# A change to a kernel

A Trainium2 kernel in raw Bass. Each change is traced through the code before it is run; then its result is given, and at the end why.

## The inputs

From the reference program:

~~~python
kernel_name = 'mk_decoder_postln_d1_seqx_r8_d5aff5'
~~~

The reference program's inputs, by name, type and shape:

~~~text
x: float32 [64, 64, 256]
ctx_2048: float32 [64, 64, 256]
mask_1xSxS2_ff0: float32 [1, 64, 64]
L0_attn_qkv: float32 [256, 768]
L0_attn_o_proj: float32 [256, 256]
L0_attn_gamma: float32 [256]
L0_attn_beta: float32 [256]
L0_xattn_Wq: float32 [256, 2048]
L0_xattn_bq: float32 [2048]
L0_xattn_Wk: float32 [256, 512]
L0_xattn_bk: float32 [512]
L0_xattn_Wv: float32 [256, 512]
L0_xattn_bv: float32 [512]
L0_xattn_Wo: float32 [2048, 256]
L0_xattn_qn_w: float32 [128]
L0_xattn_kn_w: float32 [128]
L0_ffn_gate_w: float32 [64, 256]
L0_ffn_gu_w: float32 [64, 128, 256]
L0_ffn_dp_w: float32 [64, 256, 64]
L0_ffn_sh_gate_w: float32 [64, 256]
L0_ffn_sh_up_w: float32 [64, 256]
L0_ffn_sh_down_w: float32 [256, 64]
L0_ffn_sh_gate1_w: float32 [1, 256]
~~~

## The kernel

This version passes the check below. Parts that the changes do not touch are left out, as marked.

~~~python
from collections import namedtuple
from contextlib import ExitStack
import concourse.bass as bass
from concourse import mybir
F32 = mybir.dt.float32
F32R = mybir.dt.float32r
BF16 = mybir.dt.bfloat16
I32 = mybir.dt.int32
U32 = mybir.dt.uint32
ALU = mybir.AluOpType
ACT = mybir.ActivationFunctionType
AX = mybir.AxisListType
P = 128
B, S, D = 64, 64, 256
C = D // P
# ... lines 16 to 20 left out
EXPERTS, INNER, TOP_K = 64, 64, 8
EPAIRS = EXPERTS // 2 + 1
GROUP = 3
GROUPS = EPAIRS // GROUP
# ... lines 25 to 36 left out
SHARED_STEPS = N // (2 * P)
SPARSE_STEPS = (N * TOP_K // P + EXPERTS) // 2
STEPS = SHARED_STEPS + SPARSE_STEPS
GU_W = EPAIRS * 512 + 256
DP_W = 2 * EPAIRS * D
# ... lines 42 to 50 left out
def decoder(nc, x, ctx, mask, qkv, o_proj, gamma, beta, wq, bq, wk, bk, wv, bv, wo, qn_w, kn_w, router, gate_up,
# ... lines 52 to 68 left out
    with ExitStack() as place:
        dp = place.enter_context(nc.sbuf_tensor("dp", [P, DP_W], F32))
# ... lines 71 to 75 left out
    attention_phase(nc, attention, x, ctx, mask, qkv, o_proj, gamma, beta, wq, bq, wk, bk, wv, bv, wo, qn_w, kn_w,
                    router, x1_d, slot_d, row_d, meta_d, place_d, first_d, bound_d, count, jump, gate_up, down, gu, dp,
# ... lines 78 to 82 left out
    expert_phase(nc, expert, combine, out, slot_d, row_d, meta_d, y_d, shared_d, place_d, first_d, bound_d, count, jump, w8, gu, dp,
# ... lines 84 to 109 left out
def attention_phase(nc, sig, x, ctx, mask, qkv, o_proj, gamma, beta, wq, bq, wk, bk, wv, bv, wo, qn_w, kn_w, router,
                    x1_d, slot_d, row_d, meta_d, place_d, first_d, bound_d, count, jump, gate_up, down, gu, dp,
                    places, rows, slot_of, weights, scattered, xrow):
    with ExitStack() as stack:
        def sb(name, shape, dt=F32):
            return stack.enter_context(nc.sbuf_tensor(name, shape, dt))
# ... lines 116 to 139 left out
        with nc.sbuf_tensor("wo_stage", [P, HEADS * D], F32) as wo_stage:
# ... lines 141 to 197 left out
        before = sb("before", [P, P], BF16)
# ... lines 199 to 217 left out
        def bank(name, n):
            return stack.enter_context(nc.psum_tensor(name, [P, n, 512], F32))
        bank_a, bank_b, bank_c, bank_d, bank_e = bank("bank_a", 2), bank("bank_b", 1), bank("bank_c", 2), \
            bank("bank_d", 2), bank("bank_e", 1)
# ... lines 222 to 260 left out
        def _(sp):
            def load_x(t):
                sp.wait_ge(sig["x_hat"], t)
                sp.dma_start(x_in[:, :], x[bass.ts(t, P), :]).then_inc(sig["x_loaded"], 16)
            def load_ctx(t):
                wait_alone(sp, sig["ctx_lo"], t, sig["sp_held"])
                sp.dma_start(ctx_in[:, :, :], ctx[:, :, bass.ts(t, P)]).then_inc(sig["ctx_loaded"], 16)
            def load_x_residual(t):
                sp.wait_ge(sig["h1_done"], t)
                sp.dma_start(x_res[:, :], x[bass.ts(t, P), :]).then_inc(sig["x_res_loaded"], 16)
            def load_x1_residual(t):
                wait_alone(sp, sig["x1_stored"], 16 * t + 16, sig["sp_held"])
                sp.wait_ge(sig["h2_done"], t)
                sp.dma_start(x1_res[:, :], x1_d[bass.ts(t, P), :]).then_inc(sig["x1_res_loaded"], 16)
            def store_x1(t):
                sp.wait_ge(sig["x1_normed"], t + 1)
                sp.dma_start(x1_d[bass.ts(t, P), :], x1[:, :]).then_inc(sig["x1_stored"], 16)
            def store_row(tile):
# ... lines 279 to 283 left out
                sp.dma_start(row_d[bass.ts(t, P), :], xrow[slot][:, :])\
                    .then_inc(sig[f"row_stored{slot}"], 16)
            def store_meta(t):
                wait_alone(sp, sig["slots_kept"], t + 1, sig["sp_held"])
                sp.wait_ge(sig["route_w"], t + 1)
                sp.dma_start(meta_d[bass.ts(t, P), :], meta[:, :]).then_inc(sig["meta_stored"], 16)
            def load_down():
# ... lines 291 to 295 left out
                own = dp[0:INNER, :].rearrange("p (g a h n) -> p g a h n", g=GROUPS, a=GROUP, h=2)
                for g in range(GROUPS):
                    for h in range(2):
                        sp.dma_start(own[:, g, :, h, :],
                                     down[g, h * INNER:(h + 1) * INNER, :].rearrange("p (a n) -> p a n", a=GROUP))\
                          .then_inc(weights["dp_in"], 16)
                sp.dma_start(dp[INNER:P, 8 * D:9 * D], down[GROUPS - 1, 0:INNER, 2 * D:3 * D])\
# ... lines 303 to 320 left out
            def clear(t):
# ... lines 322 to 325 left out
                elif pages_left:
                    rows = slot_d[bass.ds(FAR_ROW + (t - FAR_FROM) * (FAR_CHUNK * P), FAR_CHUNK * P), :]
# ... lines 328 to 381 left out
        def _(pool):
# ... lines 383 to 465 left out
            def scatter(tile, k):
# ... lines 467 to 472 left out
                nc.gpsimd.indirect_dma_start(
                    out=slot_d[:, :],
                    out_offset=bass.IndirectOffsetOnAxis(ap=xrow[slot][:, SLOT8 + k:SLOT8 + k + 1].bitcast(U32), axis=0),
# ... lines 476 to 497 left out
        def _(pe):
            def transpose_in(target, source):
                for c in range(C):
                    last = nc.tensor.transpose(target[:, c * P:(c + 1) * P], source[:, c * P:(c + 1) * P],
                                               identity[:, :])
                return last
            def product(target, left, right):
                for n, (a, b) in enumerate(PASSES):
                    for c in range(C):
                        last = nc.tensor.matmul(target, left[a][:, c, :], right(b, c), start=(n == 0 and c == 0),
                                                stop=(n == len(PASSES) - 1 and c == C - 1))
                return last
# ... lines 510 to 520 left out
            def self_transpose(t):
                pe.wait_ge(sig["qk_copied"], t + 1)
                pe.wait_ge(sig["v_copied"], t + 1)
                for c in range(2 * C):
                    last = nc.tensor.transpose(bank_a[:, 0, c * P:(c + 1) * P], qk[:, c * P:(c + 1) * P],
                                               identity[:, :])
                last.then_inc(sig["qk_transposed"], 1)
            def self_score(t):
                pe.wait_ge(sig["qkt_copied"], t + 1)
                for c in range(C):
                    last = nc.tensor.matmul(bank_a[:, 1, 0:P], qkt[:, c, :], qkt[:, C + c, :], start=(c == 0),
                                            stop=(c == C - 1))
                last.then_inc(sig["self_scored"], 1)
# ... lines 534 to 537 left out
            def self_attend(t):
                pe.wait_ge(sig["self_pt_copied"], t + 1)
                for c in range(C):
                    last = nc.tensor.matmul(bank_b[:, 0, c * P:(c + 1) * P], v[:, c * P:(c + 1) * P], p1t[:, :],
                                            start=True, stop=True)
                last.then_inc(sig["self_out"], 1)
            def self_output(t):
# ... lines 545 to 547 left out
                for c in range(C):
                    last = nc.tensor.matmul(bank_b[:, 0, 0:D], o1t[:, c, :], o_w[:, c, :], start=(c == 0),
                                            stop=(c == C - 1))
                last.then_inc(sig["self_proj"], 1)
# ... lines 552 to 578 left out
            def query_transpose(t, n):
# ... lines 580 to 585 left out
                for h in range(half):
                    last = nc.tensor.transpose(bank_c[:, h // 4, (h % 4) * P:(h % 4 + 1) * P], q2s[:, n * half + h, :],
                                               identity[:, :])
                last.then_inc(sig["q_transposed"], 1)
            def key_transpose(t):
# ... lines 591 to 595 left out
                for g in range(KV):
                    last = nc.tensor.transpose(bank_e[:, 0, g * P:(g + 1) * P], k2s[:, g, :], identity[:, :])
                last.then_inc(sig["k_transposed"], 1)
            def cross_score(t):
                pe.wait_ge(sig["kt_copied"], t + 1)
                pe.wait_ge(sig["qt_copied"], 2 * t + 2)
                for n in range(2):
                    for p in range(PAIRS):
                        last = nc.tensor.matmul(bank_c[:, n, p * S:(p + 1) * S],
                                                q2t[:, n, 2 * p:2 * p + 2, :].rearrange("p h s -> p (h s)"),
                                                k2t[:, p // 2, n * S:(n + 1) * S], start=True, stop=True)
                    last.then_inc(sig["scored"], 1)
            def cross_probs_transpose(t):
                pe.wait_ge(sig["cross_probs"], t + 1)
                pe.wait_ge(sig["h2_done"], t)
                for p in range(PAIRS):
                    last = nc.tensor.transpose(bank_d[:, p // 4, (p % 4) * P:(p % 4 + 1) * P],
                                               s2[:, p, :, :].rearrange("p a b -> p (a b)"), identity[:, :])
                last.then_inc(sig["cross_pt"], 1)
            def cross_attend(t, m):
# ... lines 616 to 620 left out
                for g in range(2 * m, 2 * m + 2):
                    for n in range(2):
                        last = nc.tensor.matmul(bank_d[:, n, (g % 2) * 256:(g % 2 + 1) * 256],
                                                v2[n * S:(n + 1) * S, g, :], p2t[n * S:(n + 1) * S, 2 * g:2 * g + 2, :],
                                                start=True, stop=True)
                last.then_inc(sig["cross_out"], 1)
            def cross_output(t):
# ... lines 628 to 630 left out
                for n, (a, b) in enumerate(PASSES):
                    for h in range(HEADS):
                        last = nc.tensor.matmul(bank_d[:, 0, 0:D], o2t[a][:, h, :], wo_w[b][:, h, :],
                                                start=(n == 0 and h == 0),
                                                stop=(n == len(PASSES) - 1 and h == HEADS - 1))
                last.then_inc(sig["cross_proj"], 1)
# ... lines 637 to 642 left out
            def route_score(t):
                pe.wait_ge(sig["x2t_copied"], t + 1)
                for c in range(C):
                    last = nc.tensor.matmul(bank_r[:, 0:EXPERTS + 1], x2t[:, c, :], router_w[:, c, :],
                                            start=(c == 0), stop=(c == C - 1))
                last.then_inc(sig["routed"], 1)
# ... lines 649 to 685 left out
        def _(act):
            def copy(done, target, source, start, count):
                act.wait_ge(sig[start], count)
                nc.scalar.activation(target, source, ACT.Copy).then_inc(sig[done], 1)
# ... lines 690 to 728 left out
            def copy_keys(t):
# ... lines 730 to 732 left out
                nc.scalar.activation(flat(k2t[:, :, :]), bank_e[:, 0, :], ACT.Copy, scale=key_scale[:, :])\
# ... lines 734 to 788 left out
        def _(dve):
# ... lines 790 to 1041 left out
            def table_depth():
# ... lines 1043 to 1049 left out
                nc.vector.tensor_scalar(scaled, expert, float(INNER), None, ALU.mult)\
# ... lines 1051 to 1053 left out
                nc.vector.tensor_scalar(by_pair, pair, -float(2 * INNER * GROUP - 1), None, ALU.mult)\
                    .then_inc(sig["row_found"], 1)
                nc.vector.tensor_scalar(by_group, group, float(2 * INNER * GROUP - GROUP), None, ALU.mult)\
# ... lines 1057 to 1061 left out
                nc.vector.scalar_tensor_tensor(rowi[:, :, 1], expert, float(INNER * GROUP), by_group,
                                               ALU.mult, ALU.add).then_inc(sig["depth"], 1)
            def table_rows():
# ... lines 1065 to 1069 left out
                nc.vector.scalar_tensor_tensor(place_of[:, :, 0], pair, 512.0 - 2 * INNER, scaled,
# ... lines 1071 to 1120 left out
                at(c, bias_keys)
                at(c, query_square, 1)
                at(c, query_norm)
                at(c, key_square)
                at(d, cross_out_low, 0)
            def ahead(i):
                if i == 0:
                    dve.wait_ge(sig["causal_made"], 1)
                elif i == 2:
                    dve.wait_ge(sig["small_loaded"], 16 * SMALL)
                    nc.vector.tensor_tensor(qn_c[:, :], qn_c[:, :], kn_c[:, :], ALU.mult)\
                        .then_inc(sig["key_scale_a"], 1)
                    dve.wait_ge(sig["key_scale_a"], 1)
                    nc.vector.tensor_scalar_mul(key_scale[:, :], qn_c[:, :], float(HD) ** -0.5)\
                        .then_inc(sig["key_scale"], 1)
            pipeline(dve, step, ahead=ahead, middle=mid_way)
            for make in (table_counts, table_whole, table_tiles):
                make()
            for k in range(6):
                table_scan(k)
            table_opened()
            for c in range(3):
                table_find(c)
            for make in (table_depth, table_rows, table_starts):
                make()
COMBINE_SIGNALS = """
shared_in rows_in0 rows_in1 rows_in2 rows_in3 rows_in4 weighed gathered chained stats moments var rstd normed constants4
 out_stored0 out_stored1 out_stored2 out_stored3
""".split()
EXPERT_SIGNALS = """
slots_in metas_in
identity_zeroed3 identity_made3 numbered
slots_numbered slots_open
x_in0 x_in1 x_in2 x_in3 x_in4 x_in5 x_in6 x_in7
x_turned x_copied gate_up_done silu_done gated inner_turned inner_copied y_ready y_copied
row_matched row_named row_bounded
y_stored0 y_stored1 y_stored2 y_stored3 y_scattered0 y_scattered1 y_scattered2 y_scattered3
slots_as_float w_matched w_kept w_summed
""".split()
def expert_phase(nc, sig, end, out, slot_d, row_d, meta_d, y_d, shared_d, place_d, first_d, bound_d, count, jump, w8, gu, dp,
                 places, rows, slot_of, weights, scattered, down):
    with ExitStack() as stack:
        def sb(name, shape, dt=F32):
            return stack.enter_context(nc.sbuf_tensor(name, shape, dt))
        LOADS = 5
        BY_PE = 4
        BY_DVE = TOP_K - BY_PE
        results = [sb(f"results{n}", [P, TOP_K, D]) for n in range(LOADS)]
        weighed = [sb(f"weighed{n}", [P, BY_PE, D]) for n in range(3)]
        total = [sb(f"total{n}", [P, D]) for n in range(4)]
        result = [sb(f"result{n}", [P, D]) for n in range(4)]
        sb("down_home_rest", [P, DP_W - (LOADS * TOP_K + 3 * BY_PE + 8) * D])
        shared_late = sb("shared_late", [P, TILES - 2 * KEPT, D])
        sb("gate_up_home_rest", [P, GU_W - (TILES - 2 * KEPT) * D])
        sb("tables_home", [P, 4 * TILE_ROWS + 6 * SPARSE_STEPS])
        stat = sb("stat", [P, 2, 6])
        mv = sb("mv", [P, 4, 2])
        ve = sb("ve", [P, 4])
        rs = sb("rs", [P, 4])
        minus_half = sb("minus_half4", [P, 1])
        identity = sb("identity3", [P, P])
        x_in = [sb(f"x_rows{n}", [P, 2, XW]) for n in range(8)]
        xt = [sb(f"x_turned{n}", [P, 2, C, P]) for n in range(2)]
        silu = [sb(f"silu{n}", [P, 2, INNER]) for n in range(2)]
        inter = [sb(f"inter{n}", [P, 2, INNER]) for n in range(2)]
        inter_t = [sb(f"inter_t{n}", [P, P]) for n in range(2)]
        y = [sb(f"y{n}", [P, 2, D]) for n in range(4)]
        beyond = sb("outside", [P, 2 * SPARSE_STEPS], U32)
        part = sb("part", [P, 1])
        column = sb("column", [P, TOP_K])
        match = [sb(f"match{n}", [P, 2, TOP_K]) for n in range(2)]
        matched = [sb(f"matched{n}", [P, 2]) for n in range(2)]
        named = [sb(f"named{n}", [P, 2], U32) for n in range(2)]
        target = [sb(f"target{n}", [P, 2], U32) for n in range(8)]
        slots = sb("slots", [P, TILES, TOP_K], U32)
        slots_f = slots[:, :, :].bitcast(F32)
        metas = sb("metas", [P, TILES // 2, 2 * EXPERTS])
        shared_kept = sb("shared_kept", [P, 2 * KEPT, D])
        w_match = sb("w_match", [P, TOP_K, EXPERTS])
        def bank(name, n):
            return stack.enter_context(nc.psum_tensor(name, [P, n, 512], F32))
        with nc.psum_tensor("bank_s", [P, 4, 512], F32) as bank_s:
            pass
        bank_x, bank_g, bank_i, bank_y = bank("bank_x", 2), bank("bank_g", 2), bank("bank_i", 2), bank("bank_y", 2)
        later = SHARED_STEPS - SHARED_FIRST
        order = [("shared", k) for k in range(SHARED_FIRST)]
        for n in range(SPARSE_STEPS):
            order.append(("sparse", n))
            if n % 11 == 10 and n // 11 < later:
                order.append(("shared", SHARED_FIRST + n // 11))
        META_STEPS, META_TILES = (4, 16, 60, 88), TILES // 4
        steps_of = {step: s for s, step in enumerate(order)}
        def sparse(s):
            return order[s][0] == "sparse"
        def number(s):
            return order[s][1]
        def stays(s):
            return not sparse(s) and number(s) < KEPT
        def y_free(s):
            while s >= 0 and stays(s):
                s -= 4
            if s < 0:
                return None
            uses = sum(order[k][0] == order[s][0] and not stays(k) for k in range(s % 4, s + 1, 4))
            if sparse(s):
                return sig[f"y_scattered{s % 4}"], 32 * uses
            return sig[f"y_stored{s % 4}"], 16 * uses
        def results_loaded(t):
            return end[f"rows_in{t % LOADS}"], 16 * (t // LOADS + 1)
        def rows_loaded(s):
            return sig[f"x_in{s % 8}"], sum(48 if sparse(k) else 16 for k in range(s % 8, s + 1, 8))
        block = stack.enter_context(nc.Block())
        @block.sync
        def _(sp):
            def store_shared(s):
                k = number(s)
                sp.wait_ge(sig["y_copied"], s + 1)
                sp.dma_start(shared_d[2 * P * k:2 * P * (k + 1), :].rearrange("(j p) d -> p j d", p=P),
                             y[s % 4][:, :, :]).then_inc(sig[f"y_stored{s % 4}"], 16)
            def free_rows(s):
                if s >= 8:
                    sp.wait_ge(sig["x_turned"], s - 7)
                    if sparse(s):
                        sp.wait_ge(sig["y_ready"], s - 7)
                    if sparse(s - 8):
                        sp.wait_ge(sig["row_named"], number(s - 8) + 1)
                    else:
                        sp.wait_ge(sig["y_copied"], s - 7)
            def load_shared(s):
                k = number(s)
                free_rows(s)
                sp.dma_start(x_in[s % 8][:, :, :],
                             row_d[2 * P * k:2 * P * (k + 1), :].rearrange("(j p) d -> p j d", p=P))\
                  .then_inc(sig[f"x_in{s % 8}"], 16)
            regs = [sp.alloc_register(f"row_reg{n}") for n in range(4)]
            down_rows = down.rearrange("g p (a n) -> (g p a) n", a=GROUP)
            def load_sparse(s):
                free_rows(s)
                i = 2 * 2 * number(s)
                sp.reg_load(regs, rows[0:1, i:i + 4])
                done = sig[f"x_in{s % 8}"]
                for j in range(2):
                    at = sp.snap(regs[2 * j], min_val=1, max_val=SLOT_ROWS - P)
                    sp.dma_start(x_in[s % 8][:, j, :], slot_d[bass.ds(at, P), :]).then_inc(done, 16)
                at = sp.snap(regs[3], min_val=0, max_val=(GROUPS * P - INNER) * GROUP + GROUP - 1)
                sp.dma_start(dp[INNER:P, s % 8 * D:(s % 8 + 1) * D], down_rows[bass.ds(at, INNER, GROUP), :])\
                  .then_inc(done, 16)
            def load(s):
                if not sparse(s):
                    load_shared(s)
                    return
                if number(s) == 0:
                    sp.wait_ge(weights["tables_in"], 48)
                    for slot in range(2):
                        sp.wait_ge(scattered[slot], 16 * TOP_K * (TILES // 2))
                load_sparse(s)
            for s in range(8):
                load(s)
            for s in range(STEPS):
                if not sparse(s) and not stays(s):
                    store_shared(s)
                if s + 8 < STEPS:
                    load(s + 8)
                if s in META_STEPS:
                    t = META_STEPS.index(s) * META_TILES
                    rows_of = slice(t * P, (t + META_TILES) * P)
                    home = t % (2 * META_TILES)
                    if t >= 2 * META_TILES:
                        sp.wait_ge(sig["w_summed"], t - META_TILES)
                    sp.dma_start(metas[:, home:home + META_TILES, :], meta_d[rows_of, :].rearrange("(t p) e -> p t e", p=P))\
# ... lines 1291 to 1293 left out
            for n in range(4):
                sp.wait_ge(sig[f"y_stored{n}"], 16 * sum(not sparse(s) and not stays(s) for s in range(n, STEPS, 4)))
            sp.wait_ge(sig["gate_up_done"], STEPS)
            for t in range(2 * KEPT, TILES, SHARED_LOAD):
                sp.dma_start(shared_late[:, t - 2 * KEPT:t - 2 * KEPT + SHARED_LOAD, :],
                             shared_d[t * P:(t + SHARED_LOAD) * P, :].rearrange("(t p) d -> p t d", p=P))\
                  .then_inc(end["shared_in"], 16)
            sp.wait_ge(sig["y_ready"], STEPS)
            for n in range(4):
                sp.wait_ge(sig[f"y_scattered{n}"], 32 * sum(sparse(s) for s in range(n, STEPS, 4)))
            def load_results(t):
                if t >= LOADS:
                    sp.wait_ge(end["chained"], BY_DVE * (t - LOADS + 1))
                    sp.wait_ge(end["gathered"], t - LOADS + 1)
                sp.dma_start(results[t % LOADS][:, 0:TOP_K, :].rearrange("p k d -> p (k d)"),
                             y_d[t * P * COLS:(t + 1) * P * COLS, :].rearrange("(p k) d -> p (k d)", k=COLS))\
                  .then_inc(end[f"rows_in{t % LOADS}"], 16)
            for t in range(TILES):
                load_results(t)
        @block.gpsimd
        def _(pool):
            nc.gpsimd.memset(identity[:, :], 0.0).then_inc(sig["identity_zeroed3"], 1)
            pool.wait_ge(sig["identity_zeroed3"], 1)
            nc.gpsimd.affine_select(out=identity[:, :], in_=identity[:, :], compare_op=ALU.not_equal, fill=1.0,
                                    base=0, pattern=[[-1, P]], channel_multiplier=1).then_inc(sig["identity_made3"], 1)
            nc.gpsimd.memset(minus_half[:, :], -0.5).then_inc(end["constants4"], 1)
            def fill(out, pattern, base, step):
                nc.gpsimd.iota(out, pattern, base=base, channel_multiplier=step,
                               allow_small_or_imprecise_dtypes=True).then_inc(sig["numbered"], 1)
            fill(part[:, :], [[0, 1]], 0, 1)
            fill(column[:, :], [[1, TOP_K]], 0, 0)
            def scatter(s):
                n = number(s)
                pool.wait_ge(sig["y_copied"], s + 1)
                pool.wait_ge(sig["row_bounded"], n + 1)
                for j in range(2):
                    nc.gpsimd.indirect_dma_start(
                        out=y_d[:, :],
                        out_offset=bass.IndirectOffsetOnAxis(ap=target[n % 8][:, j:j + 1], axis=0),
                        in_=y[s % 4][:, j, :], in_offset=None, bounds_check=N * COLS - 1, oob_is_err=False)\
                        .then_inc(sig[f"y_scattered{s % 4}"], 16)
            for s in range(STEPS):
                if sparse(s):
                    scatter(s)
            for n in range(4):
                pool.wait_ge(sig[f"y_scattered{n}"], 32 * sum(sparse(s) for s in range(n, STEPS, 4)))
            def root(t):
                pool.wait_ge(end["var"], t + 1)
                nc.gpsimd.tensor_tensor(rs[:, t % 4:t % 4 + 1], ve[:, t % 4:t % 4 + 1], minus_half[:, :], ALU.pow)\
                    .then_inc(end["rstd"], 1)
            pool.wait_ge(end["constants4"], 1)
            for t in range(TILES):
                root(t)
        @block.tensor
        def _(pe):
            regs = [[pe.alloc_register(f"place_reg{n}_{m}") for m in range(3)] for n in range(3)]
            held = {}
            shared_at = (EPAIRS - 1) * 512, EXPERTS * D
            def load_places(s):
                i = 2 * 2 * number(s)
                own = regs[s % 3]
                pe.reg_load(own, places[0:1, i:i + 3])
                held[s] = (pe.snap(own[0], min_val=0, max_val=shared_at[0]),
                           pe.snap(own[1], min_val=0, max_val=shared_at[1]),
                           pe.snap(own[2], min_val=0, max_val=shared_at[0]))
            def turn_x(s):
                pe.wait_ge(*rows_loaded(s))
                if s >= 2:
                    pe.wait_ge(sig["x_copied"], s - 1)
                for j in range(2):
                    for c in range(C):
                        mm = nc.tensor.transpose(bank_x[:, s % 2, (2 * j + c) * P:(2 * j + c + 1) * P],
                                                 x_in[s % 8][:, j, c * P:(c + 1) * P], identity[:, :])
                mm.then_inc(sig["x_turned"], 1)
            def gate_and_up(s):
                if s == 0:
                    pe.wait_ge(weights["gu_in"], 16 * GROUPS)
                if sparse(s):
                    if number(s) == 0:
                        pe.wait_ge(weights["tables_in"], 48)
                    load_places(s)
                pe.wait_ge(sig["x_copied"], s + 1)
                if s >= 2:
                    pe.wait_ge(sig["gated"], s - 1)
                for j in range(2):
                    first = held[s][2 * j] if sparse(s) else shared_at[0]
                    for c in range(C):
                        w = gu[:, bass.ds(first + c * P, 512)].rearrange("p (w x) -> p w x", w=2)[:, :, 0:INNER]
                        mm = nc.tensor.matmul(bank_g[:, s % 2, j * P:(j + 1) * P], xt[s % 2][:, j, c, :], w,
                                              start=(c == 0), stop=(c == C - 1))
                mm.then_inc(sig["gate_up_done"], 1)
            def turn_inner(s):
                pe.wait_ge(sig["gated"], s + 1)
                if s >= 2:
                    pe.wait_ge(sig["inner_copied"], s - 1)
                nc.tensor.transpose(bank_i[:, s % 2, 0:P], inter[s % 2][:, :, :].rearrange("p j x -> p (j x)"),
                                    identity[:, :]).then_inc(sig["inner_turned"], 1)
            def project(s):
# ... lines 1392 to 1404 stand in the diff
                if s < STEPS:
                    turn_x(s)
                if 0 <= s - 1 < STEPS:
                    gate_and_up(s - 1)
                if 0 <= s - 2 < STEPS:
                    turn_inner(s - 2)
                if 0 <= s - 3 < STEPS:
                    project(s - 3)
            def gather(t):
                pe.wait_ge(*results_loaded(t))
                if t >= 4:
                    pe.wait_ge(end["chained"], BY_DVE * (t - 4) + 1)
                sums = bank_s[:, t % 4, 0:D]
                if t == 2 * KEPT:
                    pe.wait_ge(end["shared_in"], 16 * (TILES - 2 * KEPT) // SHARED_LOAD)
                shared = shared_kept[:, t, :] if t < 2 * KEPT else shared_late[:, t - 2 * KEPT, :]
                nc.tensor.matmul(sums, identity[:, :], shared, start=True, stop=False)
                for n in range(BY_PE):
                    pe.wait_ge(end["weighed"], BY_PE * t + n + 1)
                    mm = nc.tensor.matmul(sums, identity[:, :], weighed[t % 3][:, n, :], start=False,
                                          stop=(n == BY_PE - 1))
                mm.then_inc(end["gathered"], 1)
            for t in range(TILES):
                gather(t)
        @block.scalar
        def _(act):
            def copy_x(s):
                act.wait_ge(sig["x_turned"], s + 1)
                if s >= 2:
                    act.wait_ge(sig["gate_up_done"], s - 1)
                nc.scalar.activation(xt[s % 2][:, :, :, :].rearrange("p j c n -> p (j c n)"), bank_x[:, s % 2, :],
                                     ACT.Copy).then_inc(sig["x_copied"], 1)
            def gate(s):
                act.wait_ge(sig["gate_up_done"], s + 1)
                if s >= 2:
                    act.wait_ge(sig["gated"], s - 1)
                nc.scalar.activation(silu[s % 2][:, :, :],
                                     bank_g[:, s % 2, 0:2 * P].rearrange("p (j x) -> p j x", j=2)[:, :, 0:INNER],
                                     ACT.Silu).then_inc(sig["silu_done"], 1)
            def copy_inner(s):
                act.wait_ge(sig["inner_turned"], s + 1)
                if s >= 2:
                    act.wait_ge(sig["y_ready"], s - 1)
                nc.scalar.activation(inter_t[s % 2][:, :], bank_i[:, s % 2, 0:P], ACT.Copy)\
                    .then_inc(sig["inner_copied"], 1)
            for s in range(STEPS + 2):
                if s < STEPS:
                    copy_x(s)
                if 0 <= s - 1 < STEPS:
                    gate(s - 1)
                if 0 <= s - 2 < STEPS:
                    copy_inner(s - 2)
            def weigh(t):
                act.wait_ge(*results_loaded(t))
                if t >= 3:
                    act.wait_ge(end["gathered"], t - 2)
                for n in range(BY_PE):
                    nc.scalar.activation(weighed[t % 3][:, n, :], results[t % LOADS][:, BY_DVE + n, :], ACT.Copy,
                                         scale=w8[:, t, BY_DVE + n:BY_DVE + n + 1]).then_inc(end["weighed"], 1)
            def store(t):
                act.wait_ge(end["normed"], t + 1)
                act.dma_start(out[bass.ts(t, P), :], result[t % 4][:, :]).then_inc(end[f"out_stored{t % 4}"], 16)
            act.wait_ge(sig["w_summed"], TILES)
            for t in range(TILES + 4):
                if t < TILES:
                    weigh(t)
                if t >= 4:
                    store(t - 4)
            for n in range(4):
                act.wait_ge(end[f"out_stored{n}"], 16 * (TILES // 4))
        @block.vector
        def _(dve):
            def table_slots():
                dve.wait_ge(sig["numbered"], 2)
                dve.wait_ge(weights["tables_in"], 48)
                nc.vector.tensor_scalar(slot_of[:, 0, :], slot_of[:, 0, :], part[:, :], None, ALU.add)\
                    .then_inc(sig["slots_numbered"], 1)
                nc.vector.tensor_scalar(slot_of[:, 1, :], slot_of[:, 1, :], part[:, :], None, ALU.is_le)\
                    .then_inc(sig["slots_open"], 1)
                nc.vector.tensor_scalar(slot_of[:, 2, :], slot_of[:, 2, :], part[:, :], None, ALU.is_gt)\
                    .then_inc(sig["slots_open"], 1)
                dve.wait_ge(sig["slots_open"], 2)
                nc.vector.tensor_tensor(slot_of[:, 1, :], slot_of[:, 1, :], slot_of[:, 2, :], ALU.max)\
                    .then_inc(sig["slots_open"], 1)
                dve.wait_ge(sig["slots_open"], 3)
                nc.vector.tensor_scalar(beyond[:, :], slot_of[:, 1, :], float(1 << 20), None, ALU.mult)\
                    .then_inc(sig["slots_open"], 1)
            def match_row(s):
                n = number(s)
                dve.wait_ge(*rows_loaded(s))
                if n == 0:
                    dve.wait_ge(sig["slots_numbered"], 1)
                if n >= 2:
                    dve.wait_ge(sig["row_named"], n - 1)
                for j in range(2):
                    nc.vector.scalar_tensor_tensor(match[n % 2][:, j, :], x_in[s % 8][:, j, SLOT8:SLOT8 + TOP_K].bitcast(U32),
                                                   slot_of[:, 0, 2 * n + j:2 * n + j + 1], column[:, :], ALU.is_equal,
                                                   ALU.mult, accum_out=matched[n % 2][:, j:j + 1])\
                        .then_inc(sig["row_matched"], 1)
            def name_row(s):
                n = number(s)
                dve.wait_ge(sig["row_matched"], 2 * n + 2)
                nc.vector.tensor_tensor(named[n % 2][:, :], matched[n % 2][:, :], x_in[s % 8][:, :, TOK], ALU.add)\
                    .then_inc(sig["row_named"], 1)
            def bound_row(s):
                n = number(s)
                dve.wait_ge(sig["row_named"], n + 1)
                if n == 0:
                    dve.wait_ge(sig["slots_open"], 4)
                if n >= 8:
                    dve.wait_ge(*y_free(steps_of["sparse", n - 8]))
                nc.vector.scalar_tensor_tensor(target[n % 8][:, :], named[n % 2][:, :], 0xFFFF,
                                               beyond[:, 2 * n:2 * n + 2], ALU.bitwise_and, ALU.bitwise_or)\
                    .then_inc(sig["row_bounded"], 1)
            def gate_inner(s):
                dve.wait_ge(sig["silu_done"], s + 1)
                if s >= 2:
                    dve.wait_ge(sig["inner_turned"], s - 1)
                nc.vector.tensor_tensor(inter[s % 2][:, :, :], silu[s % 2][:, :, :],
                                        bank_g[:, s % 2, 0:2 * P].rearrange("p (j x) -> p j x", j=2)[:, :, INNER:],
                                        ALU.mult).then_inc(sig["gated"], 1)
            def copy_y(s):
                dve.wait_ge(sig["y_ready"], s + 1)
# ... lines 1528 to 1539 stand in the diff
            def find_weights(n):
                t, stage = n // 3, n % 3
                if n % (3 * META_TILES) == 0:
                    part_of = n // (3 * META_TILES)
                    dve.wait_ge(sig["metas_in"], 16 * (part_of + 1))
                    dve.wait_ge(sig["slots_in"], 16 * (part_of + 1))
                    own = slice(t, t + META_TILES)
                    nc.vector.tensor_copy(slots_f[:, own, :], slots[:, own, :]).then_inc(sig["slots_as_float"], 1)
                    dve.wait_ge(sig["slots_as_float"], part_of + 1)
                wide = [P, TOP_K, EXPERTS]
                if stage == 0:
                    nc.vector.tensor_tensor(w_match[:, :, :], metas[:, t % (2 * META_TILES), 0:EXPERTS].unsqueeze(1).to_broadcast(wide),
                                            slots_f[:, t, :].unsqueeze(2).to_broadcast(wide), ALU.is_equal)\
                        .then_inc(sig["w_matched"], 1)
                elif stage == 1:
                    dve.wait_ge(sig["w_matched"], t + 1)
                    nc.vector.tensor_tensor(w_match[:, :, :], w_match[:, :, :],
                                            metas[:, t % (2 * META_TILES), EXPERTS:].unsqueeze(1).to_broadcast(wide), ALU.mult)\
                        .then_inc(sig["w_kept"], 1)
# ... lines 1559 to 1576 stand in the diff
                if now and 0 <= n < 3 * TILES:
                    find_weights(n)
            def chain(t, k):
                if k == 0:
                    dve.wait_ge(end["gathered"], t + 1)
                    if t >= 4:
                        dve.wait_ge(end["normed"], t - 3)
                else:
                    dve.wait_ge(end["chained"], BY_DVE * t + k)
                nc.vector.scalar_tensor_tensor(total[t % 4][:, :], results[t % LOADS][:, k, :], w8[:, t, k:k + 1],
                                               total[t % 4][:, :] if k else bank_s[:, t % 4, 0:D], ALU.mult, ALU.add)\
                    .then_inc(end["chained"], 1)
            def stats(t):
                dve.wait_ge(end["chained"], BY_DVE * (t + 1))
                nc.vector.bn_stats(stat[:, t % 2, :], total[t % 4][:, :]).then_inc(end["stats"], 1)
            def moments(t):
                dve.wait_ge(end["stats"], t + 1)
                nc.vector.bn_aggr(mv[:, t % 4, :], stat[:, t % 2, :]).then_inc(end["moments"], 1)
            def spread(t):
                dve.wait_ge(end["moments"], t + 1)
                nc.vector.tensor_scalar_add(ve[:, t % 4:t % 4 + 1], mv[:, t % 4, 1:2], LN_EPS).then_inc(end["var"], 1)
            def norm(t):
                dve.wait_ge(end["rstd"], t + 1)
                if t >= 4:
                    dve.wait_ge(end[f"out_stored{t % 4}"], 16 * (t // 4))
                nc.vector.tensor_scalar(result[t % 4][:, :], total[t % 4][:, :], mv[:, t % 4, 0:1],
                                        rs[:, t % 4:t % 4 + 1], ALU.subtract, ALU.mult).then_inc(end["normed"], 1)
            dve.wait_ge(sig["w_summed"], TILES)
            for t in range(TILES + 2):
                for k in range(BY_DVE):
                    if t < TILES:
                        chain(t, k)
                    if 0 <= t - 1 < TILES:
                        if k == 0:
                            stats(t - 1)
                        elif k == 1:
                            moments(t - 1)
                        elif k == 2:
                            spread(t - 1)
                    if k == 2 and 0 <= t - 2 < TILES:
                        norm(t - 2)
def kernel(**inputs):
    import numpy as np
    import concourse.bacc as bacc
    from concourse.bass_utils import run_bass_kernel_spmd
    def of(name):
        return np.asarray(inputs[name])
    gu = np.zeros((2 * EPAIRS, 2, INNER, D), np.float32)
    gu[:EXPERTS] = of("L0_ffn_gu_w").reshape(EXPERTS, 2, INNER, D)
    gu[EXPERTS, 0] = of("L0_ffn_sh_gate_w")
    gu[EXPERTS, 1] = of("L0_ffn_sh_up_w")
    gu = gu.reshape(GROUPS, GROUP, 2, 2, INNER, C, P).transpose(0, 6, 1, 3, 5, 2, 4)
    dp = np.zeros((2 * EPAIRS, D, INNER), np.float32)
    dp[:EXPERTS] = of("L0_ffn_dp_w")
    dp[EXPERTS] = of("L0_ffn_sh_down_w")
    dp = dp.reshape(GROUPS, GROUP, 2, D, INNER).transpose(0, 2, 4, 1, 3)
    router = np.zeros((D, EXPERTS + 1), np.float32)
    router[:, :EXPERTS] = of("L0_ffn_gate_w").T
    router[:, EXPERTS] = of("L0_ffn_sh_gate1_w")[0]
    arrays = {
        "x": of("x").reshape(N, D), "ctx": of("ctx_2048").reshape(N, C, P).transpose(2, 1, 0),
        "mask": of("mask_1xSxS2_ff0").reshape(S, S),
        "qkv": of("L0_attn_qkv"), "o_proj": of("L0_attn_o_proj"), "gamma": of("L0_attn_gamma"),
        "beta": of("L0_attn_beta"), "wq": of("L0_xattn_Wq"), "bq": of("L0_xattn_bq"), "wk": of("L0_xattn_Wk"),
        "bk": of("L0_xattn_bk"), "wv": of("L0_xattn_Wv"), "bv": of("L0_xattn_bv"), "wo": of("L0_xattn_Wo"),
        "qn_w": of("L0_xattn_qn_w"), "kn_w": of("L0_xattn_kn_w"), "router": router,
        "gate_up": gu.reshape(GROUPS, P, GROUP * 4 * P), "down": dp.reshape(GROUPS, P, GROUP * D),
    }
    arrays = {f"in_{name}": np.ascontiguousarray(a) for name, a in arrays.items()}
    nc = bacc.Bacc("TRN2", target_bir_lowering=False, num_devices=1)
    args = [nc.dram_tensor(name, a.shape, mybir.dt.from_np(a.dtype), kind="ExternalInput").ap()
            for name, a in arrays.items()]
    out = nc.dram_tensor("out", [N, D], F32, kind="ExternalOutput").ap()
    decoder(nc, *args, out)
    result = run_bass_kernel_spmd(nc, [arrays], core_ids=[0])
    return result.results[0]["out"].reshape(B, S, D)
~~~

## The check

Each version is built for the chip and then run in the instruction-level simulator with its race detector on. The run must end, and the outputs must be finite and agree with the reference within bounds. A version can fail by a data race, a semaphore race, a deadlock, NaN or inf, wrong values, a read of memory that it has not written, or a refusal by the build. The simulator fills memory that was never written with NaN and refuses most reads of bytes that still belong to an earlier tile. The race detector takes semaphore waits and drains, with what follows from them, as order. Queue order serves between TensorE's matmuls and transposes, except in the row-tile case below; on another engine it does not order a compute instruction's write after an earlier compute instruction's read, whatever the distance. It also counts as data races, when nothing orders them, two engines on one PSUM bank and 32-partition quadrant, reads included; two matmuls from different row tiles of one tiling mode into one bank and quadrant; and two Pool instructions in which different Q7 cores both read or both write the same 16 partitions, the cores being counted from each operand's start partition. A wait on an engine's compute instruction covers its earlier compute instructions. Most reads of SBUF or PSUM bytes last written under another tensor's name are refused, padding included.

## Change 1, to the kernel above

~~~diff
--- before.py
+++ after.py
@@ -1392,13 +1392,13 @@
                 if s == 0:
                     pe.wait_ge(weights["dp_in"], 16 * (2 * GROUPS + 1))
                 pe.wait_ge(sig["inner_copied"], s + 1)
-                if s >= 1:
-                    pe.wait_ge(sig["y_copied"], s)
+                if s >= 2:
+                    pe.wait_ge(sig["y_copied"], s - 1)
                 own = held[s][1] if sparse(s) else shared_at[1]
                 ring = s % 8 if sparse(s) else 8
-                nc.tensor.matmul(bank_y[:, 0, 0:D], inter_t[s % 2][0:INNER, :], dp[0:INNER, bass.ds(own, D)],
+                nc.tensor.matmul(bank_y[:, s % 2, 0:D], inter_t[s % 2][0:INNER, :], dp[0:INNER, bass.ds(own, D)],
                                  start=True, stop=True)
-                nc.tensor.matmul(bank_y[:, 1, 0:D], inter_t[s % 2][INNER:P, :], dp[INNER:P, ring * D:(ring + 1) * D],
+                nc.tensor.matmul(bank_y[:, s % 2, D:2 * D], inter_t[s % 2][INNER:P, :], dp[INNER:P, ring * D:(ring + 1) * D],
                                  start=True, stop=True).then_inc(sig["y_ready"], 1)
             pe.wait_ge(sig["identity_made3"], 1)
             for s in range(STEPS + 3):
@@ -1528,12 +1528,12 @@
                 if s >= 4 and not stays(s) and y_free(s - 4):
                     dve.wait_ge(*y_free(s - 4))
                 if sparse(s):
-                    nc.vector.tensor_copy(y[s % 4][:, :, :], bank_y[:, :, 0:D])\
+                    nc.vector.tensor_copy(y[s % 4][:, :, :].rearrange("p j d -> p (j d)"), bank_y[:, s % 2, :])\
                         .then_inc(sig["y_copied"], 1)
                     return
                 home = shared_kept[:, 2 * number(s):2 * number(s) + 2, :] if stays(s) else y[s % 4]
                 for j in range(2):
-                    last = nc.vector.scalar_tensor_tensor(home[:, j, :], bank_y[:, j, 0:D],
+                    last = nc.vector.scalar_tensor_tensor(home[:, j, :], bank_y[:, s % 2, j * D:(j + 1) * D],
                                                           x_in[s % 8][:, j, GATE:GATE + 1], x_in[s % 8][:, j, 0:D],
                                                           ALU.mult, ALU.add)
                 last.then_inc(sig["y_copied"], 1)
@@ -1559,18 +1559,18 @@
                 else:
                     dve.wait_ge(sig["w_kept"], t + 1)
                     nc.vector.tensor_reduce(w8[:, t, :], w_match[:, :, :], AX.X, ALU.add).then_inc(sig["w_summed"], 1)
-            for s in range(STEPS + 3):
+            for s in range(STEPS + 4):
                 now = s < STEPS and sparse(s)
                 if now and number(s) == 0:
                     table_slots()
                 if now:
                     match_row(s)
+                if 0 <= s - 4 < STEPS:
+                    copy_y(s - 4)
                 if 0 <= s - 1 < STEPS:
                     gate_inner(s - 1)
                 if now:
                     name_row(s)
-                if 0 <= s - 3 < STEPS:
-                    copy_y(s - 3)
                 if now:
                     bound_row(s)
                 n = number(s) - 24 if now else None
~~~

### Trace

1. The diff, hunk by hunk.
 - Hunk 1, `project(s)` on TensorE: the wait on `y_copied` loosens from `s` (for s >= 1) to `s - 1` (for s >= 2). The first matmul moves from `bank_y[:, 0, 0:D]` to `bank_y[:, s % 2, 0:D]`, the second from `bank_y[:, 1, 0:D]` to `bank_y[:, s % 2, D:2 * D]`.
 - Hunk 2, `copy_y(s)` on VectorE: the sparse path reads `bank_y[:, s % 2, :]` into `y[s % 4]` flattened. The shared path reads `bank_y[:, s % 2, j * D:(j + 1) * D]`.
 - Hunk 3, the VectorE loop: it runs `STEPS + 4` trips, with `copy_y(s - 4)` placed between `match_row` and `gate_inner`. The old `copy_y(s - 3)` goes away.

2. Shapes. `bank_y = bank("bank_y", 2)` is [128, 2, 512] fp32, so index 1 selects one 2 KiB bank. D is 256, so columns 0:256 and 256:512 fill exactly one bank, and each matmul output stays inside it. The copy reads [128, 512] and writes [128, 2*256] fp32 in SBUF. Its element order, j then d, matches where matmul 1 (j = 0) and matmul 2 (j = 1) write. VectorE may read PSUM, with one PSUM input here. For the shared path, in0 is PSUM and in1 is `x_in` in SBUF, again a single PSUM tensor. Operands legal.

3. Does the buffer turn safely between TensorE and VectorE? project(0) and project(1) wait for no copy and write banks 0 and 1. project(2) waits `y_copied >= 1`, which is copy_y(0), the reader of bank 0. project(3) waits for 2, copy_y(1), the reader of bank 1. In the middle, project(50) waits for 49, which is copy_y(48), bank 0. For the last step, project(STEPS-1) waits for STEPS-2 copies, so copy_y(STEPS-3), of the same parity, is done. In the shared path only `last` increments, but a wait on an engine's compute instruction covers its earlier compute instructions. In the other direction `dve.wait_ge(sig["y_ready"], s + 1)` guards each read, and the increment sits on the second matmul, which completes after the first. While copy_y(s) reads bank s%2, project(s+1) writes the other bank. No VectorE-against-TensorE conflict here.

4. Could the later copy make a cycle? On VectorE trip s, copy_y(s-4) needs project(s-4), which TensorE issues on its trip s-1. That trip also holds turn_x(s-1), gate_and_up(s-2) and turn_inner(s-3).
 - turn_inner(s-3) needs `gated >= s-2`, which is gate_inner(s-3) on VectorE trip s-2, earlier.
 - gate_and_up(s-2) needs `gated >= s-3`, earlier still.
 - project(s-4) needs copy_y(s-6), on trip s-2.
 - turn_x(s-1) needs rows s-1. Their load waits `y_copied >= s-8`, which is copy_y(s-9) on VectorE trip s-5, or a `row_named` that is equally old.

 With s = 10: copy_y(6) needs project(6), on TensorE trip 9. turn_inner(7) there needs gate_inner(7), on VectorE trip 8. No cycle on this path.

5. SP and Pool against the shift. `store_shared(s)` waits `y_copied >= s + 1`, so copy_y(s) on VectorE trip s+4. Before that, match_row needs rows up to s+4, while SP has issued loads up to s+7. Enough lead. copy_y(s) waits `y_free(s - 4)`, an older scatter or store. Scatter s-4 needs copy_y(s-4) and bound_row for that step, both on earlier trips. bound_row for n waits for the scatter of n-8, whose copy is many trips back: the sparse step eight before lies at least 8 steps back, and its copy runs 4 trips after it. Closed.

6. The tail: trip s = STEPS + 3 runs copy_y(STEPS-1). The `find_weights` arguments depend on `now` and `number(s)`, which the extra trip leaves as None. Every y_copied count is reached. For `x_in`, copy_y of a shared step reads `x_in[s % 8]`, and `free_rows` for s waits `y_copied >= s - 7`, which includes copy_y(s-8). The moved read stays protected.

7. Next, the two matmuls against each other. In the new code:
 `nc.tensor.matmul(bank_y[:, s % 2, 0:D], inter_t[s % 2][0:INNER, :], dp[0:INNER, ...], start=True, stop=True)`
 `nc.tensor.matmul(bank_y[:, s % 2, D:2 * D], inter_t[s % 2][INNER:P, :], dp[INNER:P, ...], start=True, stop=True)`
 INNER is 64. The first contracts over partitions 0..63, so its row tile starts at 0. The second contracts over 64..127, so its row tile starts at 64. Both have M = 128 and a tile of 64 rows by 128 columns, so one tiling mode and two row tiles. Both outputs cover partitions 0..127, all four quadrants.

 In the old code the destinations were bank 0 and bank 1, never shared within the pair. Now for s = 0 both go to bank 0, for s = 1 both to bank 1, and so on.

8. Does anything order the pair? Between them there is no wait, no drain and no other instruction; the only increment is on the second. Queue order remains. The Trainium skill's PSUM page says different row tiles may not access the same PSUM bank at the same time and that software must synchronise them. It also reports that such writes into one bank × quadrant raise the collision error on the chip, with silently wrong sums at very small widths. Disjoint columns are no defence, because the conflict is by bank × quadrant. The TensorE page describes matmuls from distinct row groups as running concurrently, starting about 4 ns apart, so the overlap is real. The check's detector names the same case: queue order does not serve across row tiles.

9. Would the `start=True` of the second matmul harm the data? It clears the written-bits of the bank, not the data, and the first matmul is a finished group that nothing accumulates onto. The values would be right if ordered, so the failure is not a value error.

10. Weighing. Steps 3 to 6 found the copy delay, the parity and the waits sound. Step 7 is met at the first project(0), on every schedule, since nothing separates the pair. The forecast is a data race reported on `bank_y` between two TensorE writes from row tiles 0 and 64 in one bank and quadrant, ahead of any other kind of failure.

Verdict before the run: it fails with a data race (chance of passing: 4 in 100).

### Result

The version failed with a data race.

~~~text
PsumBankConflict: PSUM bank conflict (core 0): PE WRITE(bank_y) and the earlier PE WRITE(bank_y) both use PSUM bank 6, partitions 0-31, and nothing orders them: the earlier instruction is PE instruction #5439 and engine PE is only synchronized with PE instructions through #5429. PSUM collision: two Tensor Engine matmuls from different row tiles (stationary operands at SBUF partitions 0 and 64, tiling mode 64x128) write the same PSUM bank quadrant (partitions 0-127 and 0-127) without ordering. The PE array runs different row tiles of one tiling mode concurrently; on trn2 this is NRT error 1004 (PSUM_COLLISION) at 4 or more fp32 columns per matmul and silently wrong sums at 1-2 columns.
Prior Instruction I-10905 :  PE Matmult wait:S[inner_copied]>=1 out=[dt.float32@bank_y_set:[[1024, 128], [1, 256]]] in=[dt.float32@dp_set+16384:[[16896, 64], [1, 256]], dt.float32@inter_t0_set:[[128, 64], [1, 128]]] start_tensor_calc=True stop_tensor_calc=True tile_size=(64, 128) tile_position=(0, 0) 
Current Instruction I-10906 :  PE Matmult out=[dt.float32@bank_y_set+256:[[1024, 128], [1, 256]]] in=[dt.float32@dp_set+1083392:[[16896, 64], [1, 256]], dt.float32@inter_t0_set+8192:[[128, 64], [1, 128]]] start_tensor_calc=True stop_tensor_calc=True tile_size=(64, 128) tile_position=(64, 0)  update:S[y_ready]++1
~~~

## Trying a fix

Steps 7 and 8 found this fault: I-10905 at tile position (0, 0) and I-10906 at (64, 0) share bank 6 with no wait between. The first matmul now counts on `y_ready` too, which the second awaits; every other `y_ready` count doubles.

~~~diff
--- before.py
+++ after.py
@@ -1242,5 +1242,5 @@
                     sp.wait_ge(sig["x_turned"], s - 7)
                     if sparse(s):
-                        sp.wait_ge(sig["y_ready"], s - 7)
+                        sp.wait_ge(sig["y_ready"], 2 * (s - 7))
                     if sparse(s - 8):
                         sp.wait_ge(sig["row_named"], number(s - 8) + 1)
@@ -1299,5 +1299,5 @@
                              shared_d[t * P:(t + SHARED_LOAD) * P, :].rearrange("(t p) d -> p t d", p=P))\
                   .then_inc(end["shared_in"], 16)
-            sp.wait_ge(sig["y_ready"], STEPS)
+            sp.wait_ge(sig["y_ready"], 2 * STEPS)
             for n in range(4):
                 sp.wait_ge(sig[f"y_scattered{n}"], 32 * sum(sparse(s) for s in range(n, STEPS, 4)))
@@ -1397,6 +1397,8 @@
                 own = held[s][1] if sparse(s) else shared_at[1]
                 ring = s % 8 if sparse(s) else 8
-                nc.tensor.matmul(bank_y[:, s % 2, 0:D], inter_t[s % 2][0:INNER, :], dp[0:INNER, bass.ds(own, D)],
+                half = nc.tensor.matmul(bank_y[:, s % 2, 0:D], inter_t[s % 2][0:INNER, :], dp[0:INNER, bass.ds(own, D)],
                                  start=True, stop=True)
+                half.then_inc(sig["y_ready"], 1)
+                pe.wait_ge(sig["y_ready"], 2 * s + 1)
                 nc.tensor.matmul(bank_y[:, s % 2, D:2 * D], inter_t[s % 2][INNER:P, :], dp[INNER:P, ring * D:(ring + 1) * D],
                                  start=True, stop=True).then_inc(sig["y_ready"], 1)
@@ -1445,5 +1447,5 @@
                 act.wait_ge(sig["inner_turned"], s + 1)
                 if s >= 2:
-                    act.wait_ge(sig["y_ready"], s - 1)
+                    act.wait_ge(sig["y_ready"], 2 * (s - 1))
                 nc.scalar.activation(inter_t[s % 2][:, :], bank_i[:, s % 2, 0:P], ACT.Copy)\
                     .then_inc(sig["inner_copied"], 1)
@@ -1525,5 +1527,5 @@
                                         ALU.mult).then_inc(sig["gated"], 1)
             def copy_y(s):
-                dve.wait_ge(sig["y_ready"], s + 1)
+                dve.wait_ge(sig["y_ready"], 2 * s + 2)
                 if s >= 4 and not stays(s) and y_free(s - 4):
                     dve.wait_ge(*y_free(s - 4))
~~~

The second matmul starts only after the first has completed, so the two row tiles no longer meet in the bank. Each step now adds two counts, and the four printed waits on SP, ScalarE and VectorE ask for the doubled totals. The risk is a use of `y_ready` in a left-out line, which is unlikely. Steps 3 to 6 support the parity and the later copy, so a pass is likely. Chance of passing: 90 in 100.

The patched version passed the check.

The run bears out the cause, and for the check the patch cures the fault: the wait on `2 * s + 1` orders the pair; the patched version was not run on a chip. The doubled waits were tested only together. The later copy and the loosened `y_copied` wait stay. The patch gives up the overlap of the two matmuls of a step. A semaphore of its own for the first matmul could also carry the order, leaving the other `y_ready` counts alone.

## Why change 1 failed

The rule comes from the message and from the Trainium skill's PSUM page: different row tiles may not access one bank at the same time, and software must order them. Before the change, the lines `bank_y[:, 0, 0:D]` and `bank_y[:, 1, 0:D]` kept the pair in separate banks. A chip would meet this fault too: 256 columns is well above the 4 at which that page measured error 1004.

The trace in hindsight. Steps 7 and 8 decided it. The parity waits of step 3 (project(50) needs copy_y(48)), the trips of step 4 and the row counts of step 5 agree with the code, except that the `row_named` which step 4 calls equally old comes from `name_row(s-9)` on trip s-9, older than trip s-5, so its conclusion stands. The patched version keeps the later copy and the loosened `y_copied` wait and passes, which supports steps 3 to 6 for the check. It also keeps both halves in one bank, so its pass supports step 9 in this layout: once the pair is ordered, the values are right in the simulator.

To carry over. When matmul outputs are packed into fewer PSUM banks, compare the start partitions of the stationary operands: two that form different row tiles of one tiling mode and write the same 32-partition quadrant need separate banks or a real wait or an explicit drain between them, even at disjoint columns.
